# Two top-4 mixture-of-experts passes around a grouped-query attention stage

A Trainium2 kernel in raw Bass, and a series of changes to it. Each change is traced through the code, then its result is given.

The kernel keeps 1024 tokens of 256 channels in `x_res` as eight tiles of 128 and runs `ffn(0)`, an attention stage and `ffn(1)`. In each pass the vector engine gives every token four slots, and GpSimd scatters the token rows into `xg_dram`, where each of 16 experts owns `CAP` = 1152 rows and pad rows stand behind its tokens. The sync queue reads 47 tiles of 128 rows back, the tensor, scalar and vector engines apply the expert weights, and GpSimd adds the results with accumulating DMAs into three buffers `acc_dram[f]`. The sync queue then loads those sums, and the vector engine adds them to `x_res`. Counting semaphores order the engines: a DMA adds 16 on completion and a compute instruction adds 1.

## The inputs

The reference program's inputs, by name, type and shape:

~~~text
L0_attn_x: float32 [1, 1024, 256]
L0_attn_Wq: float32 [256, 256]
L0_attn_bq: float32 [256]
L0_attn_Wk: float32 [256, 64]
L0_attn_bk: float32 [64]
L0_attn_Wv: float32 [256, 64]
L0_attn_bv: float32 [64]
L0_attn_Wo: float32 [256, 256]
L0_attn_bo: float32 [256]
L0_ffn_gate_w: float32 [16, 256]
L0_ffn_sgate_w: float32 [1, 256]
L0_ffn_w13: float32 [16, 352, 256]
L0_ffn_w2: float32 [16, 256, 176]
L0_ffn_shared_gate_up_w: float32 [1408, 256]
L0_ffn_shared_down_w: float32 [256, 704]
~~~

## The kernel

This version passes the check below. Parts that the changes do not touch are left out, as marked.

~~~python
import concourse.bass as bass
from concourse import mybir
from contextlib import ExitStack
F32, F16, BF16, I32 = mybir.dt.float32, mybir.dt.float16, mybir.dt.bfloat16, mybir.dt.int32
ALU, ACT, AX = mybir.AluOpType, mybir.ActivationFunctionType, mybir.AxisListType
P = 128
T, D = 1024, 256
TT = T // P
KC = D // P
NE, FE, FS = 16, 176, 704
TOPK = 4
FEXP = NE * FE
MX = FEXP // P
MT = -(-(FEXP + FS) // P)
FR = FEXP + FS - (MT - 1) * P
assert 2 * FR == P
NS = MT - MX
NX = T * 4 // P + NE - 1
FB = FE - P
WGU = 2 * KC * FE
WE_N = 2 * WGU + 4 * D
OFF_A, OFF_B = 2 * WGU, 2 * WGU + 2 * D
NST = 4
CAP = T + P
XR = D + NE + 16
PACK = 6
NG_E = 4
WC = 3 * D
NG = NE + 1
NC = 2
CH = T // NC
TPC = TT // NC
NP = TT // 2
NH, NKV, HD = 32, 8, 8
GQ = NH // NKV
QW, KW = NH * HD, NKV * HD
QKV = QW + 2 * KW
ROW = 32
GLO = P // ROW
GHI = NKV // GLO
EPS = 1e-5
WS = 64.0
NEG = -1.0e30
SCALE = HD ** -0.5
RING = 3
NA = 3
ORDER = (0, 1, 3, 4, 7, 6, 5, 2)
PLAN = ("111b1c0001b1c000000d0b13b000d00c0130b300d0000300300b30000b30220b000d0020300030d0300030300030022c0030"
# ... lines 49 to 61 left out
UH = NH // GHI
NROT = 4
LN_TILES = (TPC, 2)
LOW_POOL = (0, 1, 2, 3, 4, 5)
OUT_DVE = (3, 6)
LN_BASE = (0, 2, 6)
RINGED = ("pj", "kx", "q1", "m", "q2", "f1", "f2b", "f3")
# ... lines 69 to 75 left out
def attention_schedule():
    PE, DVE, ACTE, POOL = range(4)
# ... lines 78 to 131 left out
def staging_jobs():
    jobs = [("S", s) for s in range(NS)]
    for g, pairs in enumerate(((0, 2, 4), (6, 8, 10), (12, 14, 16), (18, 20))):
        jobs += [("P", m) for m in pairs] + [("A", g), ("B", g)]
    return jobs + [("Q", k) for k in range(KC)] + [("V", 0)]
# ... lines 137 to 144 left out
def build(nc, x_in, w_in, gate_in, qkvo_in, bias_in, rope_in, ident_in, mask_in, out):
    ctx = ExitStack()
    with ctx:
        def sb(name, shape, dt):
            return ctx.enter_context(nc.sbuf_tensor(name, shape, dt))
        def sem(name):
            return ctx.enter_context(nc.semaphore(name))
        psum = ctx.enter_context(nc.psum_tensor("psum", [P, 8 * 512], F32))
        bank = [psum[:, 512 * i:512 * (i + 1)] for i in range(8)]
        xg_dram = nc.dram_tensor("xg_dram", (NE * CAP + P, XR), F32).ap()
        acc_dram = [[nc.dram_tensor(f"acc_dram{f}{a}", (T + P, D), F32).ap() for a in range(NA)] for f in range(2)]
# ... lines 156 to 203 left out
        vals = sb("vals", [P, TT, NKV, 32], F32)
        early = vals[:, :, :, :].rearrange("p t g n -> p (t g n)")[:, 0:(TOPK - 1) * XR]
        early_f = early.rearrange("p (i n) -> p i n", n=XR)
        early_i = early.bitcast(I32).rearrange("p (i n) -> p i n", n=XR)
        early_h = early.bitcast(F16).rearrange("p (i n) -> p i n", n=2 * XR)
        pad_sb = sb("pad_sb", [P, XR], F32)
        pad_f = pad_sb[:, :]
        rot_a = sb("rot_a", [P, NROT, QW + KW], F32)
        maskf = rot_a[:, 0, 0:P]
# ... lines 213 to 222 left out
        whose = oT[:, :, :].rearrange("p a n -> p (a n)")[:, 0:(NX + 1) * NE].rearrange("p (i e) -> p i e", e=NE)
        tab_f = oT[0:1, 1, 256:496].rearrange("p (a n) -> p a n", a=5)
        o_rs = sb("o_rs", [P, 2, GQ, GLO], F32)
        o_tok = sb("o_tok", [P, D], F32)
        slot = o_tok[:, 0:32].bitcast(I32).rearrange("p (t k) -> p t k", t=TT)
        tab_e = o_tok[0:1, 32:32 + (NX + 1) // PACK].bitcast(I32)
        tab_r = o_tok[0:1, 80:128].bitcast(I32)
        tab_p = o_tok[0:1, 128:144].bitcast(I32)
        o_hl = sb("o_hl", [P, 2, D], F16)
        oTT = sb("oTT", [P, 2, KC, P], F16)
        st = sb("st", [P, TT, 6], F32)
        mv = sb("mv", [P, TT, 2], F32)
        sd = sb("sd", [P, TT], F32)
        rs = sb("rs", [P, TT], F32)
        lg = sb("lg", [P, TT, NG], F32)
        mx = sb("mx", [P, TT], F32)
        ex = sb("ex", [P, TT, NG], F32)
        zeros2 = ex[:, :, :].rearrange("p t n -> p (t n)")[:, 0:P]
        den = sb("den", [P, TT, 2], F32)
        rden = sb("rden", [P, TT, 2], F32)
        pr = sb("pr", [P, TT, NE + TOPK], F32)
        top = sb("top", [P, TT, 8], F32)
        rest = sb("rest", [P, TT, NE + TOPK], F32)
        coef = sb("coef", [P, 4], F32)
        add_to = sb("add_to", [P, 8], I32)
        coef_of = sb("coef_of", [P, NE], F32)
        ones = sb("ones", [P, P], F16)
        below = sb("below", [P, P], F16)
        e_row = sb("e_row", [P, NE], F32)
        step128 = sb("step128", [P, TT], F32)
# ... lines 253 to 276 left out
        s_sel = sem("s_sel")
        s_rank = sem("s_rank")
        s_rank_read = sem("s_rank_read")
        s_slot = sem("s_slot")
        s_tab = sem("s_tab")
        s_pad_src = sem("s_pad_src")
        s_tab_p = sem("s_tab_p")
        s_zero = [sem(f"s_zero{f}") for f in range(2)]
        s_token = sem("s_token")
        s_coef = sem("s_coef")
        s_scat = [sem(f"s_scat{i}") for i in range(TOPK)]
        s_pad = sem("s_pad")
        s_gu = [sem(f"s_gu{c}") for c in range(NC)]
        s_sg = [sem(f"s_sg{c}") for c in range(NC)]
        s_v = [sem(f"s_v{c}") for c in range(NC)]
        s_hhi = [sem(f"s_hhi{c}") for c in range(NC)]
        s_hlo = [sem(f"s_hlo{c}") for c in range(NC)]
        s_y = [sem(f"s_y{c}") for c in range(NC)]
        s_shared = sem("s_shared")
        s_xg = [sem(f"s_xg{i}") for i in range(8)]
        s_xgp = sem("s_xgp")
        s_xgT = sem("s_xgT")
        s_gue = sem("s_gue")
        s_sge = sem("s_sge")
        s_he = sem("s_he")
        s_hhie = sem("s_hhie")
        s_hloe = sem("s_hloe")
        s_hp = sem("s_hp")
        s_hTe = sem("s_hTe")
        s_ye = sem("s_ye")
        s_ysb = sem("s_ysb")
        s_add = [sem(f"s_add{i}") for i in range(NA)]
        s_acc_first = [sem(f"s_acc_first{g}") for g in range(NP)]
        s_acc_next = [sem(f"s_acc_next{g}") for g in range(NP)]
        s_acc = [sem(f"s_acc{g}") for g in range(NP)]
        s_zero_src = sem("s_zero_src")
        s_w_zero = sem("s_w_zero")
        s_hagain = sem("s_hagain")
        s_comb = sem("s_comb")
        s_ident = sem("s_ident")
        s_out = sem("s_out")
        s_ready = sem("s_ready")
        s_swap = sem("s_swap")
        s_rot = sem("s_rot")
        s_qkhi = sem("s_qkhi")
        s_qklo = sem("s_qklo")
        s_fill = [sem(f"s_fill{i}") for i in range(RING)]
        s_free = [sem(f"s_free{i}") for i in range(RING)]
# ... lines 325 to 333 left out
        N_CONST, N_LATE = 2 * 16, (2 + GLO) * 16
# ... lines 335 to 344 left out
        def filled(eng, e):
            eng.wait_ge(s_fill[turn[e] % RING], turn[e] // RING + 1)
            return ring_bank[turn[e] % RING]
        def taken(eng, e):
            eng.wait_ge(s_free[turn[e] % RING], turn[e] // RING + 1)
        def lows_up_to(p):
            own = p in LOW_POOL
            return s_xl[0 if own else 1], 2 * TPC + sum((q in LOW_POOL) == own for q in range(p + 1))
        def transposed_out(eng, p):
            if p in OUT_DVE:
                eng.wait_ge(s_xTd, sum(q in OUT_DVE for q in range(p + 1)))
            else:
                eng.wait_ge(s_xT, 2 * TT + sum(q not in OUT_DVE for q in range(p + 1)))
        def free_of(e):
            return s_free[turn[e] % RING]
        def tile_rows(n, kind):
            s = n % NX
            rows, first = {F32: (row_f, early_f), F16: (row_h, early_h), I32: (row_i, early_i)}[kind]
            return first[:, s, :] if s < TOPK - 1 else rows[:, n % 8, :]
        def adds_up_to(n):
            return 16 * (n // NA + 1)
        def loads_up_to(j):
            return j // NST + 1
        def job_parts(j, part):
# ... lines 369 to 376 left out
            if kind == "P":
# ... lines 378 to 383 left out
                return out
            off = OFF_A if kind == "A" else OFF_B
            at = [(0, P)] if kind == "A" else [(64, FB)] if part else [(0, 64), (64, FB)]
            return [(W_ex[r:r + rows, NG_E * i:NG_E * (i + 1), off + part * D:off + (part + 1) * D],
                     src[0:rows].rearrange("p (e n) -> p e n", e=NG_E)) for r, rows in at]
        def jobs_of_position(s, c):
            counts = (1, 1, 1, 2, 2, 2, 2, 2, 2, 2, 2, 1)
            first = 1 + sum(counts[:2 * s + c])
            return range(first, first + counts[2 * s + c])
# ... lines 393 to 396 left out
        def load_job(eng, j):
# ... lines 398 to 405 left out
            elif kind == "P":
                eng.dma_start(to.rearrange("p (m n) -> p m n", m=2),
                              w_in[i:i + 2, :, 0:2 * D].rearrange("m p n -> p m n")).then_inc(done, 16)
            else:
                rows = w_rows[NG_E * i * FE:NG_E * (i + 1) * FE, :].rearrange("(e f) n -> f e n", e=NG_E)
                to = to.rearrange("p (e n) -> p e n", e=NG_E)
                if kind == "A":
                    eng.dma_start(to, rows[0:P]).then_inc(done, 16)
                else:
                    eng.dma_start(to[0:FB], rows[P:FE]).then_inc(done, 16)
        @block.sync
        def _(sp):
            def load_tokens(f, s):
                n = f * NX + s
                if s == 0:
                    sp.wait_ge(s_tab, f + 1)
                    sp.wait_ge(s_pad, 16 * (NE * (f + 1) + 1))
                if s < TOPK:
                    sp.wait_ge(s_scat[TOPK - 1 - s], 16 * TT * (f + 1))
                if n >= 8:
                    sp.wait_ge(s_xgp, n - 7)
                    sp.wait_ge(s_coef, n - 7)
                r = sp.value_load(tab_r[0:1, s:s + 1], min_val=0, max_val=NE * CAP)
                sp.dma_start(tile_rows(n, F32), xg_dram[bass.ds(r, P), :]).then_inc(s_xg[n % 8], 16)
            def fill_pads(f):
                if f == 0:
                    sp.wait_ge(s_pad_src, 1)
                    sp.dma_start(xg_dram[NE * CAP:NE * CAP + P, :], pad_f).then_inc(s_pad, 16)
                sp.wait_ge(s_tab_p, f + 1)
                for e in range(NE):
                    r = sp.value_load(tab_p[0:1, e:e + 1], min_val=0, max_val=NE * CAP - P)
                    sp.dma_start(xg_dram[bass.ds(r, P), :], pad_f).then_inc(s_pad, 16)
            def clear_first(a):
                sp.dma_start(acc_dram[0][a].rearrange("(t p) d -> p t d", p=P),
                             zeros.unsqueeze(1).to_broadcast([P, TT + 1, D])).then_inc(s_zero[0], 16)
            def clear_second(i):
                a, half = i // 2, slice(i % 2 * P, (i % 2 + 1) * P)
                sp.dma_start(acc_dram[1][a][:, half].rearrange("(t p) d -> p t d", p=P),
                             zeros2.unsqueeze(1).to_broadcast([P, TT + 1, P])).then_inc(s_zero[1], 16)
            def load_sums(f):
                last = f * NX + NX - 1
                sp.wait_ge(s_ye, last + 1)
                for i, n in enumerate((last - 2, last - 1, last)):
                    sp.wait_ge(s_add[n % NA], adds_up_to(n))
                    done = (s_acc_first, s_acc_next, s_acc)[i]
                    for g in range(NP):
                        rows = acc_dram[f][n % NA][g * 2 * P:(g + 1) * 2 * P, :].rearrange("(t p) d -> p t d", p=P)
                        sp.dma_start(acc[(2, 0, 1)[i]][:, 2 * g:2 * g + 2, :], rows).then_inc(done[g], 16)
            xv = x_in.rearrange("(t p) d -> t p d", p=P)
            for t in range(TT):
                sp.dma_start(x_res[:, t, :], xv[t]).then_inc(s_x[t], 16)
                if t == TPC - 1:
                    sp.dma_start(ident[:], ident_in).then_inc(s_const, 16)
                    sp.dma_start(gate_f[:], gate_in).then_inc(s_const, 16)
                if t >= TT - 2:
                    load_job(sp, t - TT + 2)
            for j in range(2, NST):
                load_job(sp, j)
            sp.dma_start(maskf, mask_in[:, 0, :]).then_inc(s_late, 16)
            for gl in range(GLO):
                sp.dma_start(mask_rows_f[ROW * gl:ROW * (gl + 1)],
                             mask_in[:, 0, :].rearrange("(b q) n -> q b n", q=ROW)).then_inc(s_late, 16)
            sp.dma_start(rope[:], rope_in).then_inc(s_late, 16)
            fill_pads(0)
            ov = out.rearrange("(t p) d -> p t d", p=P)
            for f in range(2):
                if f:
                    sp.wait_ge(s_zero_src, 1)
                    for e in range(NE):
                        sp.wait_ge(s_m, max(e, 1))
                        if e < 2 * NA:
                            clear_second(e)
                    fill_pads(f)
                for s in range(NX):
                    load_tokens(f, s)
                    if f == 0 and 3 <= s < 3 + NA:
                        clear_first(s - 3)
                load_sums(f)
            for g in range(NP):
                pair = slice(2 * g, 2 * g + 2)
                sp.wait_ge(s_comb, NP + g + 1)
                sp.dma_start(ov[:, pair, :], x_res[:, pair, :]).then_inc(s_out, 16)
            sp.wait_ge(s_out, 16 * NP)
        @block.gpsimd
        def _(pool):
            def constants():
                nc.gpsimd.iota(e_row[:], pattern=[[CAP, NE]], base=1, channel_multiplier=0,
                               allow_small_or_imprecise_dtypes=True)
                nc.gpsimd.iota(step128[:], pattern=[[P, TT]], base=0, channel_multiplier=0,
                               allow_small_or_imprecise_dtypes=True)
                nc.gpsimd.iota(index[:], pattern=[[1, NX + 1]], base=0, channel_multiplier=0,
                               allow_small_or_imprecise_dtypes=True)
                for j in range(PACK):
                    nc.gpsimd.memset(place[:, j:j + 1], float(NE ** j))
                nc.gpsimd.memset(ones[:], 1.0)
                nc.gpsimd.memset(zeros, 0.0).then_inc(s_pool, 1)
                pool.wait_ge(s_pool, 1)
                nc.gpsimd.affine_select(out=below[:], in_=ones[:], pattern=[[1, P]], compare_op=ALU.is_gt, fill=0.0,
                                        base=0, channel_multiplier=-1).then_inc(s_iota, 1)
            def attention_tiles(s):
                if s == 18:
                    pool.wait_ge(s_wlo, len(jobs))
                    nc.gpsimd.memset(kT[:, 0:NKV // 2, :].rearrange("p g n -> p (g n)").bitcast(F32), 0.0)
                elif s == 24:
                    nc.gpsimd.memset(kT[:, NKV // 2:NKV, :].rearrange("p g n -> p (g n)").bitcast(F32), 0.0)
                elif s == 28:
                    nc.gpsimd.memset(kaug[:], 0.0)
                    nc.gpsimd.memset(vals[:], 0.0).then_inc(s_pool, 1)
                elif s == 30:
                    nc.gpsimd.memset(zeros2, 0.0).then_inc(s_zero_src, 1)
                elif s == 32:
                    pool.wait_ge(s_pool, 2)
                    nc.gpsimd.memset(kaug[:, :, :, 24:26], -1.0)
                    nc.gpsimd.memset(vals[:, :, :, HD:HD + 1], 1.0).then_inc(s_ready, 1)
            def pad_rows():
                nc.gpsimd.memset(pad_f[:, 0:D + NE], 0.0)
                nc.gpsimd.iota(pad_f[:, D + NE:XR].bitcast(I32), pattern=[[0, XR - D - NE]], base=T,
                               channel_multiplier=1).then_inc(s_pad_src, 1)
            def token_numbers():
                nc.gpsimd.iota(token, pattern=[[P, TT], [0, XR - D - NE]], base=0,
                               channel_multiplier=1).then_inc(s_token, 1)
            def low_parts(r):
                for t in range(TPC):
                    if r == 1 and t == 2:
                        pool.wait_ge(s_comb, NP)
                        nc.gpsimd.memset(qaug[:, :, :, 24:32], 0.0).then_inc(s_ready, 1)
                    pool.wait_ge(s_xh, r * TT + t + 1)
                    nc.gpsimd.tensor_tensor(x_hl[:, t, 1, :], xn[:, t, :], x_hl[:, t, 0, :],
                                            ALU.subtract).then_inc(s_xl[0], 1)
            def scatter(f):
                pool.wait_ge(s_token, f + 1)
                pool.wait_ge(s_slot, f + 1)
                for h in range(2):
                    pool.wait_ge(s_xl[h], low_done[h] if f else TPC)
                for k in reversed(range(TOPK)):
                    for t in range(TT):
                        nc.gpsimd.indirect_dma_start(
                            xg_dram, bass.IndirectOffsetOnAxis(ap=slot[:, t, k:k + 1], axis=0),
                            row_f[:, t, :], None).then_inc(s_scat[k], 16)
            def add_up(f, s):
                n = f * NX + s
                pool.wait_ge(s_ysb, n + 1)
                if s == 0:
                    pool.wait_ge(s_zero[f], 32 * NA if f else 16 * NA)
                if n >= NA:
                    pool.wait_ge(s_add[n % NA], adds_up_to(n - NA))
                nc.gpsimd.indirect_dma_start(
                    acc_dram[f][n % NA], bass.IndirectOffsetOnAxis(ap=add_to[:, n % 8:n % 8 + 1], axis=0),
                    y_sb[:, n % 4, :], None, compute_op=ALU.add).then_inc(s_add[n % NA], 16)
            constants()
            token_numbers()
            pad_rows()
            nc.gpsimd.memset(W_ex[:, :, OFF_B + D:WE_N].bitcast(F32), 0.0).then_inc(s_w_zero, 1)
            low_parts(0)
            scatter(0)
            for s in range(NX):
# ... lines 562 to 565 left out
            for kind, p in pool_events:
                if kind == "mx":
                    u, t, h = p, ORDER[p // 2], slice(UH * (p % 2), UH * (p % 2 + 1))
                    m_all = m_part[:, h, 0]
                    if t >= 4:
                        wholes += 1
                        pool.wait_ge(s_whole, wholes)
                    else:
                        taken(pool, last_m[u])
                    nc.gpsimd.tensor_copy(qaug[:, t, h, 24], m_all).then_inc(s_mhi, 1)
                    highs += 1
                    pool.wait_ge(s_mhi, highs)
                    nc.gpsimd.tensor_tensor(qaug[:, t, h, 25], m_all, qaug[:, t, h, 24], ALU.subtract).then_inc(s_m, 1)
                elif kind == "f2a":
                    pool.wait_ge(s_ohi, p + 1)
                    nc.gpsimd.tensor_tensor(o_hl[:, 1], o_tok[:], o_hl[:, 0], ALU.subtract).then_inc(s_olo, 1)
                else:
                    pool.wait_ge(s_xh, 2 * TT + p + 1)
                    nc.gpsimd.tensor_tensor(x_hl[:, ORDER[p], 1, :], xn[:, ORDER[p], :], x_hl[:, ORDER[p], 0, :],
                                            ALU.subtract).then_inc(s_xl[0], 1)
            token_numbers()
# ... lines 587 to 590 left out
        def _(act):
# ... lines 592 to 601 left out
                def deviation(g):
                    act.wait_ge(s_var, LN_BASE[r] + g + 1)
                    part = slice(g * LN_TILES[r], (g + 1) * LN_TILES[r])
                    nc.scalar.activation(sd[:, part], mv[:, part, 1], ACT.Sqrt).then_inc(s_sd, 1)
                def high_part(t):
                    act.wait_ge(s_xn, r * TT + t + 1)
                    nc.scalar.activation(x_hl[:, t, 0, :], xn[:, t, :], ACT.Copy).then_inc(s_xh, 1)
                def evacuate(t):
                    act.wait_ge(s_xps, r * TT + t + 1)
                    ps = bank[t % 4][:, 0:256].bitcast(F16).rearrange("p (a k n) -> p a k n", a=2, k=KC)
                    nc.scalar.activation(xT[:, :, :, t * P:(t + 1) * P], ps, ACT.Copy).then_inc(s_xT, 1)
# ... lines 613 to 629 left out
            def silu(f, s, c):
                n, rows = f * NS + s, FR if s == NS - 1 else P
                act.wait_ge(s_gu[c], n + 1)
                if n >= 1:
# ... lines 634 to 636 left out
            def high(f, s, c):
                n, rows = f * NS + s, FR if s == NS - 1 else P
                act.wait_ge(s_v[c], n + 1)
                if n >= 2:
# ... lines 641 to 643 left out
            def tokens_out(n):
                act.wait_ge(s_xgp, n + 1)
                if n >= 2:
                    act.wait_ge(s_gue, n - 1)
                nc.scalar.activation(xgT[:, n % 2, :], x_bank[n % 2][:, 0:256].bitcast(F16),
                                     ACT.Copy).then_inc(s_xgT, 1)
            def silu_expert(n):
                act.wait_ge(s_gue, n + 1)
                if n >= 2:
                    act.wait_ge(s_he, n - 1)
                nc.scalar.activation(sg_e[:, n % 2, :], gu_bank[n % 2][:, 0:FE], ACT.Silu,
                                     scale=1.0 / WS).then_inc(s_sge, 1)
            def high_expert(n):
                act.wait_ge(s_he, n + 1)
                if n >= 2:
                    act.wait_ge(s_hp, n - 1)
                nc.scalar.activation(h_hi[:, n % 2], h_e[:, n % 2, :], ACT.Copy).then_inc(s_hhie, 1)
                nc.scalar.activation(h_again[:, n % 2], h_e[:, n % 2, P:FE], ACT.Copy).then_inc(s_hagain, 1)
            def ffn(f):
                act.wait_ge(s_d, f + 1)
                if f:
                    act.wait_ge(s_zero[1], 32 * NA)
                nc.scalar.activation(ex[:], lg[:], ACT.Exp).then_inc(s_ex, 1)
                for s in range(NS):
                    for c in range(NC):
                        silu(f, s, c)
                        if f == 0:
                            for j in jobs_of_position(s, c):
                                weights_high(j)
                        high(f, s, c)
                for s in range(-1, NX + 2):
                    n = f * NX + s
                    if s + 1 < NX:
                        tokens_out(n + 1)
                    if 0 <= s < NX:
                        silu_expert(n)
                    if 0 <= s < NX:
                        high_expert(n)
                    if f == 0 and s in job_of_tile:
                        weights_high(job_of_tile[s])
# ... lines 684 to 686 left out
            for e in act_events:
                kind, t = e[0], e[1]
                if kind == "sp":
                    act.wait_ge(s_rot, t + 1)
                    if t == 0:
                        act.wait_ge(s_ready, 2)
                    q = rot_a[:, t % NROT, 0:QW].rearrange("p (h d) -> p h d", d=HD).unsqueeze(2)
                    k = rot_a[:, t % NROT, QW:QW + KW].rearrange("p (h d) -> p h d", d=HD).unsqueeze(2)
                    nc.scalar.activation(qaug[:, t].rearrange("p h (a d) -> p h a d", d=HD)[:, :, 0:4:2, :],
                                         q.to_broadcast([P, NH, 2, HD]), ACT.Copy)
                    nc.scalar.activation(kaug[:, t].rearrange("p h (a d) -> p h a d", d=HD)[:, :, 0:2, :],
                                         k.to_broadcast([P, NKV, 2, HD]), ACT.Copy).then_inc(s_qkhi, 1)
                elif kind == "kx":
                    ps = filled(act, e)[:, 0:P].bitcast(F16).rearrange("p (a n) -> p a n", a=GHI)
                    for g in range(GLO):
                        rows = slice(ROW * g, ROW * (g + 1))
                        ins = nc.scalar.activation(kT[rows, g:NKV:GLO, t * P:(t + 1) * P], ps[rows], ACT.Copy)
                    ins.then_inc(free_of(e), 1)
# ... lines 705 to 747 left out
        def _(dve):
            chain = [0]
            def link(ins):
                chain[0] += 1
                ins.then_inc(s_dve, 1)
                dve.wait_ge(s_dve, chain[0])
            def layer_norm(r):
                size = LN_TILES[r]
                def statistics(g):
# ... lines 757 to 767 left out
                    var = mv[:, g * size:(g + 1) * size, 1]
                    nc.vector.tensor_scalar(var, var, EPS, None, ALU.add).then_inc(s_var, 1)
                def normalise(t):
                    if t % size == 0:
# ... lines 772 to 777 left out
                def low_part(t):
                    dve.wait_ge(s_xh, r * TT + t + 1)
                    nc.vector.tensor_tensor(x_hl[:, t, 1, :], xn[:, t, :], x_hl[:, t, 0, :],
                                            ALU.subtract).then_inc(s_xl[1], 1)
# ... lines 782 to 808 left out
            def router(f):
# ... lines 810 to 818 left out
                nc.vector.tensor_reduce(den[:, :, 0:1], ex[:, :, 0:NE], axis=AX.X, op=ALU.add)
                link(nc.vector.tensor_scalar(den[:, :, 1:2], ex[:, :, NE:NG], 1.0, None, ALU.add))
                link(nc.vector.reciprocal(rden[:], den[:]))
                link(nc.vector.tensor_tensor(pr[:, :, 0:NE], ex[:, :, 0:NE],
                                             rden[:, :, 0:1].to_broadcast([P, TT, NE]), ALU.mult))
                for t in range(TT):
                    ins = nc.vector.max(top[:, t, :], pr[:, t, :])
                link(ins)
                link(nc.vector.memset(top[:, :, TOPK:8], -1.0))
                for t in range(TT):
                    ins = nc.vector.match_replace(out=rest[:, t, :], in_to_replace=top[:, t, :],
# ... lines 830 to 837 left out
            def chosen(keys, offset):
                at = rank[:, 0:TT * NE].rearrange("p (t e) -> p t e", t=TT)
                link(nc.vector.tensor_tensor(keys, at, offset.unsqueeze(1).to_broadcast([P, TT, NE]), ALU.add))
                link(nc.vector.scalar_tensor_tensor(out=keys, in0=rest[:, :, 0:NE], scalar=0.0, in1=keys,
                                                    op0=ALU.is_lt, op1=ALU.mult))
            def slots(f):
# ... lines 844 to 847 left out
                if f == 0:
                    dve.wait_ge(s_iota, 1)
                chosen(key, e_row[:])
                for t in range(TT):
                    ins = nc.vector.max(key8[:, t, :], key[:, t, :])
                link(ins)
                nc.vector.tensor_scalar(slot[:], key8[:, :, 0:TOPK], -1.0, None, ALU.add).then_inc(s_slot, 1)
            def tables(f, piece):
                count, nx = rank[:, TT * NE:(TT + 1) * NE], NX + 1
                numbers = index[:].unsqueeze(2).to_broadcast([P, nx, NE])
                if piece == 1:
                    link(nc.vector.tensor_scalar(tab_f[:, 3, 0:NE], e_row[0:1], -1.0, None, ALU.add))
                    nc.vector.tensor_tensor(tab_p, tab_f[:, 3, 0:NE], count[0:1], ALU.add).then_inc(s_tab_p, 1)
                    link(nc.vector.tensor_tensor(over, count.unsqueeze(2).to_broadcast([P, NE, TT]),
                                                 step128[:].unsqueeze(1).to_broadcast([P, NE, TT]), ALU.is_gt))
                    link(nc.vector.tensor_reduce(tiles_e, over, axis=AX.X, op=ALU.add))
                    link(nc.vector.tensor_scalar(tiles_e, tiles_e, 1.0, None, ALU.max))
                    link(nc.vector.tensor_tensor_scan(ends, ones[:, 0:NE], tiles_e, 0.0, ALU.mult, ALU.add))
                    link(nc.vector.tensor_tensor(starts, ends, tiles_e, ALU.subtract))
                elif piece == 2:
                    nc.vector.tensor_tensor(past, numbers, ends.unsqueeze(1).to_broadcast([P, nx, NE]), ALU.is_ge)
                    link(nc.vector.tensor_tensor(begun, numbers, starts.unsqueeze(1).to_broadcast([P, nx, NE]),
                                                 ALU.is_ge))
                elif piece == 3:
                    link(nc.vector.tensor_tensor(whose, begun, past, ALU.subtract))
                    nc.vector.tensor_reduce(tab_f[:, 4, 0:nx], past[0:1], axis=AX.X, op=ALU.add)
                    link(nc.vector.tensor_tensor(begun[0:1], past[0:1],
                                                 tiles_e[0:1].unsqueeze(1).to_broadcast([1, nx, NE]), ALU.mult))
                else:
                    nc.vector.tensor_reduce(tab_f[:, 1, 0:nx], begun[0:1], axis=AX.X, op=ALU.add)
                    link(nc.vector.tensor_scalar(tab_f[:, 0, 0:nx], tab_f[:, 4, 0:nx], NE - 1.0, None, ALU.min))
                    numbers = tab_f[:, 0, 0:nx].rearrange("p (i j) -> p i j", j=PACK)
                    link(nc.vector.tensor_tensor(numbers, numbers, place[0:1].unsqueeze(1)
                                                 .to_broadcast([1, nx // PACK, PACK]), ALU.mult))
                    link(nc.vector.tensor_reduce(tab_f[:, 3, 0:nx // PACK], numbers, axis=AX.X, op=ALU.add))
                    nc.vector.tensor_copy(tab_e, tab_f[:, 3, 0:nx // PACK])
                    link(nc.vector.tensor_scalar(tab_f[:, 2, 0:nx], index[0:1], ends[0:1, NE - 1:NE], float(P),
                                                 ALU.is_lt, ALU.mult))
                    link(nc.vector.tensor_tensor(tab_f[:, 1, 0:nx], index[0:1], tab_f[:, 1, 0:nx], ALU.subtract))
                    link(nc.vector.tensor_tensor(tab_f[:, 1, 0:nx], tab_f[:, 1, 0:nx], tab_f[:, 2, 0:nx], ALU.mult))
                    nc.vector.scalar_tensor_tensor(out=tab_r, in0=tab_f[:, 4, 0:nx], scalar=float(CAP),
                                                   in1=tab_f[:, 1, 0:nx], op0=ALU.mult, op1=ALU.add).then_inc(s_tab, 1)
            def weights_low(j):
                dve.wait_ge(s_whi, j + 1)
# ... lines 892 to 897 left out
            def gated(f, s, c):
                n, rows = f * NS + s, FR if s == NS - 1 else P
                up = bank[c][FR:P, :] if s == NS - 1 else bank[2 + c][:, :]
                dve.wait_ge(s_sg[c], n + 1)
# ... lines 902 to 911 left out
            def shared_out(f, t):
                dve.wait_ge(s_y[t // TPC], (f + 1) * NS)
                nc.vector.scalar_tensor_tensor(out=x_res[:, t, :], in0=bank[4 + t // 2][:, (t % 2) * D:(t % 2 + 1) * D],
                                               scalar=rden[:, t, 1:2], in1=x_res[:, t, :], op0=ALU.mult,
                                               op1=ALU.add).then_inc(s_shared, 1)
            def gated_expert(n):
                dve.wait_ge(s_sge, n + 1)
# ... lines 919 to 922 left out
            def hidden_out(n):
                dve.wait_ge(s_hp, n + 1)
                if n >= 2:
                    dve.wait_ge(s_ye, n - 1)
                nc.vector.tensor_copy(hTe[:, n % 2, :], h_bank[n % 2][:, 0:192].bitcast(F16)).then_inc(s_hTe, 1)
            def low_expert(n):
                dve.wait_ge(s_hhie, n + 1)
                nc.vector.tensor_tensor(h_lo[:, n % 2], h_e[:, n % 2, :], h_hi[:, n % 2],
                                        ALU.subtract).then_inc(s_hloe, 1)
            def coefficient(f, s):
                n = f * NX + s
                dve.wait_ge(s_xg[n % 8], 16 * (n // 8 + 1))
                if n >= 8:
                    dve.wait_ge(s_add[(n - 8) % NA], adds_up_to(n - 8))
                nc.vector.tensor_copy(add_to[:, n % 8:n % 8 + 1], tile_rows(n, I32)[:, D + NE:D + NE + 1])
                nc.vector.scalar_tensor_tensor(out=coef_of[:], in0=tile_rows(n, F32)[:, D:D + NE], scalar=1.0,
                                               in1=whose[:, s, :], op0=ALU.mult, op1=ALU.mult,
                                               accum_out=coef[:, n % 4:n % 4 + 1]).then_inc(s_coef, 1)
            def result_out(n):
                dve.wait_ge(s_ye, n + 1)
                dve.wait_ge(s_coef, n + 1)
                if n >= 4:
                    dve.wait_ge(s_add[(n - 4) % NA], adds_up_to(n - 4))
                nc.vector.tensor_scalar(y_sb[:, n % 4, :], y_bank[n % 2][:, 0:D], coef[:, n % 4:n % 4 + 1], None,
                                        ALU.mult).then_inc(s_ysb, 1)
            def add_first(f, g):
                pair = slice(2 * g, 2 * g + 2)
                dve.wait_ge(s_acc_first[g], 16 * (f + 1))
                link(nc.vector.tensor_tensor(x_res[:, pair, :], x_res[:, pair, :], acc[2][:, pair, :], ALU.add))
            def add_next(f, g):
                pair = slice(2 * g, 2 * g + 2)
                dve.wait_ge(s_acc_next[g], 16 * (f + 1))
                link(nc.vector.tensor_tensor(x_res[:, pair, :], x_res[:, pair, :], acc[0][:, pair, :], ALU.add))
            def combine(f, g):
                pair = slice(2 * g, 2 * g + 2)
                dve.wait_ge(s_acc[g], 16 * (f + 1))
                nc.vector.tensor_tensor(x_res[:, pair, :], x_res[:, pair, :], acc[1][:, pair, :],
                                        ALU.add).then_inc(s_comb, 1)
            def ffn(f):
                router(f)
                for s in range(NS):
                    for c in range(NC):
                        gated(f, s, c)
                        if (s, c) == (0, 0):
                            slots(f)
                        if f == 0:
                            for j in jobs_of_position(s, c):
                                weights_low(j)
                        low(f, s, c)
                    if 1 <= s <= 4:
                        tables(f, s)
                    if s == 1:
                        if f == 0:
                            dve.wait_ge(s_late, N_LATE)
                            nc.vector.tensor_copy(identb[:], ident[:])
                            nc.vector.tensor_copy(maskb[:], maskf)
                for t in range(TT):
                    shared_out(f, t)
                dve.wait_ge(s_shared, (f + 1) * TT)
                link(nc.vector.memset(h_hl[:, :, 192 + FE:448], 0.0))
                for s in range(NX + 2):
                    n = f * NX + s
                    if s < NX:
                        coefficient(f, s)
                        gated_expert(n)
                    if 1 <= s < NX + 1:
                        hidden_out(n - 1)
                    if s < NX:
                        low_expert(n)
                    if s >= 2:
                        result_out(n - 2)
                    if f == 0 and s in job_of_tile:
                        weights_low(job_of_tile[s])
                for g in range(NP):
                    add_first(f, g)
                for g in range(NP):
                    add_next(f, g)
# ... lines 1000 to 1008 left out
            for e in dve_events:
                kind, t = e[0], e[1]
                if kind == "va":
# ... lines 1012 to 1020 left out
                    if t:
                        link(ins)
                        var = mv[:, :, 1] if t == 1 else mv[:, ORDER[-1]:ORDER[-1] + 1, 1]
                        nc.vector.tensor_scalar(var, var, EPS, None, ALU.add).then_inc(s_var, 1)
                elif kind == "sd":
                    dve.wait_ge(s_sd, LN_BASE[2] + t + 1)
# ... lines 1027 to 1042 left out
                elif kind == "pj":
# ... lines 1044 to 1067 left out
                    dve.wait_ge(s_swap, t + 1)
                    nc.vector.tensor_tensor(ra, ra, rot_b[:, :], ALU.add).then_inc(s_rot, 1)
                elif kind == "sp":
                    dve.wait_ge(s_rot, t + 1)
# ... lines 1072 to 1102 left out
                elif kind == "f3":
                    ps = filled(dve, e)
                    t = ORDER[t]
                    nc.vector.scalar_tensor_tensor(out=x_res[:, t, :], in0=ps[:, 0:D], scalar=1.0 / WS,
                                                   in1=x_res[:, t, :], op0=ALU.mult,
                                                   op1=ALU.add).then_inc(free_of(e), 1)
            ffn(1)
            for g in range(NP):
# ... lines 1111 to 1193 left out
                def rows(part, off, parts=P):
                    at = off + part * D
                    return W_ex[0:parts, bass.ds(e, 1), at:at + D].rearrange("p o n -> p (o n)")
# ... lines 1197 to 1203 left out
            def logits(t):
                return split_product(bank[6][:, t * NG:(t + 1) * NG],
                                     lambda a, k: xT[:, a, k, t * P:(t + 1) * P],
                                     lambda b, k: gate_h[:, b, k, :], KC)
            def ffn(f):
                if f == 0:
                    pe.wait_ge(s_glo, 1)
                    for t in range(TT):
                        pe.wait_ge(s_xT, t + 1)
                        ins = logits(t)
                    ins.then_inc(s_lg, 1)
                for c in range(NC):
                    gate_up(f, 0, c)
                pe.wait_ge(s_sel, f + 1)
                if f == 0:
                    pe.wait_ge(s_iota, 1)
                every = (TT + 1) * NE
                nc.tensor.matmul(bank[7][:, 0:every], below[:], sel[:].rearrange("p t e -> p (t e)"),
                                 start=True, stop=False, skip_group_check=True)
                for t in range(TT):
                    later = TT - t
                    ins = nc.tensor.matmul(
                        bank[7][:, (t + 1) * NE:every].rearrange("p (t e) -> p t e", e=NE), ones[:],
                        sel[:, t, :].unsqueeze(1).to_broadcast([P, later, NE]),
                        start=False, stop=t == TT - 1, skip_group_check=True)
                ins.then_inc(s_rank, 1)
                for s in range(1, NS):
                    for c in range(NC):
                        gate_up(f, s, c)
                        if s == 1 and c == 0:
                            pe.wait_ge(s_rank_read, f + 1)
                        down(f, s - 1, c)
                for c in range(NC):
                    down(f, NS - 1, c)
                pe.wait_ge(s_tab, f + 1)
                expert, packed = {}, None
                for s in range(-1, NX + 2):
                    n = f * NX + s
                    if s + 1 < NX:
                        tokens(n + 1)
                    if 0 <= s < NX:
                        expert_gate_up(f, s, expert[s])
                    if s + 1 < NX:
                        i, j = divmod(s + 1, PACK)
                        if j == 0:
                            packed = pe.value_load(tab_e[0:1, i:i + 1], min_val=0, max_val=NE ** PACK - 1)
                        expert[s + 1] = pe.snap((packed >> 4 * j) & NE - 1)
                    if s >= 2:
                        if s == 2:
                            pe.wait_ge(s_shared, (f + 1) * TT)
                        expert_down(f, s - 2, expert.pop(s - 2))
                    if 1 <= s < NX + 1:
                        if s == 1:
                            pe.wait_ge(s_shared, f * TT + TPC)
                        hidden(n - 1)
# ... lines 1259 to 1408 left out
def program_and_arrays(np, bacc, x, Wq, bq, Wk, bk, Wv, bv, Wo, bo, gate_w, sgate_w, w13, w2, sgu, sdn):
# ... lines 1410 to 1412 left out
    def lhs(rows):
        full = np.zeros((MT * P, D), f32)
        full[:len(rows)] = rows
        return full.reshape(MT, P, KC, P).transpose(0, 3, 2, 1).reshape(MT, P, D)
# ... lines 1417 to 1430 left out
    sign = np.tile(np.array([-1.0, 1.0], f32), HD // 2)
# ... lines 1432 to 1439 left out
    aps = [nc.dram_tensor(k, a.shape, F32, kind="ExternalInput").ap() for k, a in arrays.items()]
    out = nc.dram_tensor("out_dram", (T, D), F32, kind="ExternalOutput").ap()
# ... lines 1442 to 1444 left out
~~~

## The check

Each version is built for the chip and then run in the instruction-level simulator with its race detector on. The run must end, and the outputs must be finite and agree with the reference within bounds. A version can fail by a data race (a PSUM bank conflict among them), a semaphore race, a deadlock, NaN or inf, wrong values, a read of memory that it has not written, or a refusal by the build. The simulator fills memory that was never written with NaN and refuses most reads of bytes that still belong to an earlier tile.

## Change 1, to the kernel above

~~~diff
--- before.py
+++ after.py
@@ -286,6 +286,7 @@
         s_coef = sem("s_coef")
         s_scat = [sem(f"s_scat{i}") for i in range(TOPK)]
         s_pad = sem("s_pad")
+        s_laid = sem("s_laid")
         s_gu = [sem(f"s_gu{c}") for c in range(NC)]
         s_sg = [sem(f"s_sg{c}") for c in range(NC)]
         s_v = [sem(f"s_v{c}") for c in range(NC)]
@@ -419,7 +420,7 @@
                 n = f * NX + s
                 if s == 0:
                     sp.wait_ge(s_tab, f + 1)
-                    sp.wait_ge(s_pad, 16 * (NE * (f + 1) + 1))
+                    sp.wait_ge(s_pad, 16 * (NE + 1))
                 if s < TOPK:
                     sp.wait_ge(s_scat[TOPK - 1 - s], 16 * TT * (f + 1))
                 if n >= 8:
@@ -427,14 +428,16 @@
                     sp.wait_ge(s_coef, n - 7)
                 r = sp.value_load(tab_r[0:1, s:s + 1], min_val=0, max_val=NE * CAP)
                 sp.dma_start(tile_rows(n, F32), xg_dram[bass.ds(r, P), :]).then_inc(s_xg[n % 8], 16)
-            def fill_pads(f):
-                if f == 0:
-                    sp.wait_ge(s_pad_src, 1)
-                    sp.dma_start(xg_dram[NE * CAP:NE * CAP + P, :], pad_f).then_inc(s_pad, 16)
-                sp.wait_ge(s_tab_p, f + 1)
+            def fill_pads():
+                sp.wait_ge(s_pad_src, 1)
+                sp.dma_start(xg_dram[NE * CAP:NE * CAP + P, :], pad_f).then_inc(s_pad, 16)
+                sp.wait_ge(s_tab_p, 1)
                 for e in range(NE):
                     r = sp.value_load(tab_p[0:1, e:e + 1], min_val=0, max_val=NE * CAP - P)
                     sp.dma_start(xg_dram[bass.ds(r, P), :], pad_f).then_inc(s_pad, 16)
+            def lay_pads(e):
+                sp.dma_start(xg_dram[e * CAP:(e + 1) * CAP, :].rearrange("(j p) d -> p j d", p=P),
+                             pad_f.unsqueeze(1).to_broadcast([P, CAP // P, XR])).then_inc(s_laid, 16)
             def clear_first(a):
                 sp.dma_start(acc_dram[0][a].rearrange("(t p) d -> p t d", p=P),
                              zeros.unsqueeze(1).to_broadcast([P, TT + 1, D])).then_inc(s_zero[0], 16)
@@ -466,7 +469,7 @@
                 sp.dma_start(mask_rows_f[ROW * gl:ROW * (gl + 1)],
                              mask_in[:, 0, :].rearrange("(b q) n -> q b n", q=ROW)).then_inc(s_late, 16)
             sp.dma_start(rope[:], rope_in).then_inc(s_late, 16)
-            fill_pads(0)
+            fill_pads()
             ov = out.rearrange("(t p) d -> p t d", p=P)
             for f in range(2):
                 if f:
@@ -475,7 +478,7 @@
                         sp.wait_ge(s_m, max(e, 1))
                         if e < 2 * NA:
                             clear_second(e)
-                    fill_pads(f)
+                        lay_pads(e)
                 for s in range(NX):
                     load_tokens(f, s)
                     if f == 0 and 3 <= s < 3 + NA:
@@ -537,6 +540,8 @@
                 pool.wait_ge(s_slot, f + 1)
                 for h in range(2):
                     pool.wait_ge(s_xl[h], low_done[h] if f else TPC)
+                if f:
+                    pool.wait_ge(s_laid, 16 * NE)
                 for k in reversed(range(TOPK)):
                     for t in range(TT):
                         nc.gpsimd.indirect_dma_start(
~~~

The change replaces the second pass's pad fill after the token counts with `lay_pads`, which writes `pad_f` over every expert's whole region of `xg_dram` before the scatter. Two things are to be checked: whether every `lay_pads` write has landed before second-pass `scatter` and `load_tokens` touch those rows, and whether all first-pass accesses to `xg_dram` have finished before `lay_pads` overwrites them.

Each `lay_pads(e)` writes the 1152 rows of one expert as nine blocks of 128 and adds 16 to `s_laid`, so the 16 calls reach 256. In the second pass `scatter` runs `pool.wait_ge(s_laid, 16 * NE)`, the full 256, ahead of its first indirect DMA. `load_tokens(1, 0)` waits for `s_scat[3]` at `16 * TT * (f + 1)` = 256, of which the first pass supplies 128. Reaching 256 needs second-pass scatters, themselves issued behind `s_laid`. All pads have therefore landed before either one touches a row.

In the first pass the sync queue waits for `s_pad` at 272, which is 17 fills, and for all four `s_scat` at 128, eight scatters each. A read n raises `s_xg`; `coefficient` waits for it and raises `s_coef`; `result_out` waits for that and raises `s_ysb`; `add_up` waits for that and raises `s_add`. `load_sums(0)` waits for `s_add` at 240, 256 and 256, which is 15 + 16 + 16 = 47 adds, hence 47 finished reads. These waits precede `lay_pads` on the sync engine, so no first-pass access to `xg_dram` is in flight.

Verdict: it passes the check.

Result: the version passed the check.

## Change 2, to the kernel above

~~~diff
--- before.py
+++ after.py
@@ -419,7 +419,7 @@
                 n = f * NX + s
                 if s == 0:
                     sp.wait_ge(s_tab, f + 1)
-                    sp.wait_ge(s_pad, 16 * (NE * (f + 1) + 1))
+                    sp.wait_ge(s_pad, 16 * (NE + 1))
                 if s < TOPK:
                     sp.wait_ge(s_scat[TOPK - 1 - s], 16 * TT * (f + 1))
                 if n >= 8:
~~~

The change makes `load_tokens` wait for `s_pad` to reach `16 * (NE + 1)` in both passes, where the threshold used to grow with `f`. Two things are to be checked: whether every pad row written by `fill_pads(1)` has landed before a second-pass `load_tokens` reads it, and whether `16 * (NE + 1)` counts all first-pass increments of `s_pad`.

`fill_pads(1)` issues 16 DMAs on the sync queue. Each writes 128 rows of `pad_f` at the row in `tab_p`, just past one expert's tokens, and together they take `s_pad` from 272 to 528. `load_tokens(1, 0)` now waits for `16 * (NE + 1)` = 272, a value reached in the first pass. Its `s_tab` and `s_scat` waits follow `tables` and `scatter`, and neither waits for `s_pad`. For n = 47 to 54, `s_xgp` and `s_coef` are needed at 40 to 47, which the first 47 tiles supply.

Sharing the queue does not help: the Trainium skill's page "DMA: Bandwidth & Descriptors" says a DMA that reads an earlier DMA's bytes needs a wait on that DMA's completion semaphore. Unless expert 0's tokens fill their last tile exactly, that tile thus reads `xg_dram` rows that the first of the 16 fills may still be writing.

`fill_pads(0)` issues one DMA under `if f == 0` plus 16 more, and 17 × 16 is 272. The threshold counts every first-pass increment and no second-pass one, so the second pass races.

Verdict: it fails with a data race.

Result: the version failed with a data race.

~~~text
RaceCondition: Single-core race (core 0)
READ(xg_dram) without proper synchronization with prior op WRITE(xg_dram) that updates s_pad to 288, but this READ only waited on s_pad >= 272. Both are SDMA packets (numbered per (queue, engine) ring, over the whole run, in the order their producers registered them): prior is packets on HWDGE queue of SP (qSPDynamicHW) engines 0,1,2,3,4,5,6,7,8,9,10,11,12,13,14,15 (#105 on engine 0); current is packets on HWDGE queue of SP (qSPDynamicHW) engines 0,1,2,3,4,5,6,7,8,9,10,11,12,13,14,15 (#122 on engine 0): the two DMAs spray these bytes over their engines differently (or the simulator does not kn [cut]
[cut]
~~~

## Change 3, on top of change 1

~~~diff
--- before.py
+++ after.py
@@ -310,7 +310,6 @@
         s_acc_first = [sem(f"s_acc_first{g}") for g in range(NP)]
         s_acc_next = [sem(f"s_acc_next{g}") for g in range(NP)]
         s_acc = [sem(f"s_acc{g}") for g in range(NP)]
-        s_zero_src = sem("s_zero_src")
         s_w_zero = sem("s_w_zero")
         s_hagain = sem("s_hagain")
         s_comb = sem("s_comb")
@@ -442,9 +441,10 @@
                 sp.dma_start(acc_dram[0][a].rearrange("(t p) d -> p t d", p=P),
                              zeros.unsqueeze(1).to_broadcast([P, TT + 1, D])).then_inc(s_zero[0], 16)
             def clear_second(i):
-                a, half = i // 2, slice(i % 2 * P, (i % 2 + 1) * P)
-                sp.dma_start(acc_dram[1][a][:, half].rearrange("(t p) d -> p t d", p=P),
-                             zeros2.unsqueeze(1).to_broadcast([P, TT + 1, P])).then_inc(s_zero[1], 16)
+                a, c = divmod(i, 3)
+                sp.wait_ge(s_scat[TOPK - 1 - a], 32 * TT)
+                sp.dma_start(acc_dram[1][a].rearrange("(c t p) d -> c p t d", c=3, p=P)[c],
+                             pad_f[:, 0:D].unsqueeze(1).to_broadcast([P, (TT + 1) // 3, D])).then_inc(s_zero[1], 16)
             def load_sums(f):
                 last = f * NX + NX - 1
                 sp.wait_ge(s_ye, last + 1)
@@ -473,12 +473,11 @@
             ov = out.rearrange("(t p) d -> p t d", p=P)
             for f in range(2):
                 if f:
-                    sp.wait_ge(s_zero_src, 1)
                     for e in range(NE):
                         sp.wait_ge(s_m, max(e, 1))
-                        if e < 2 * NA:
-                            clear_second(e)
                         lay_pads(e)
+                    for i in range(3 * NA):
+                        clear_second(i)
                 for s in range(NX):
                     load_tokens(f, s)
                     if f == 0 and 3 <= s < 3 + NA:
@@ -514,8 +513,6 @@
                 elif s == 28:
                     nc.gpsimd.memset(kaug[:], 0.0)
                     nc.gpsimd.memset(vals[:], 0.0).then_inc(s_pool, 1)
-                elif s == 30:
-                    nc.gpsimd.memset(zeros2, 0.0).then_inc(s_zero_src, 1)
                 elif s == 32:
                     pool.wait_ge(s_pool, 2)
                     nc.gpsimd.memset(kaug[:, :, :, 24:26], -1.0)
@@ -551,7 +548,7 @@
                 n = f * NX + s
                 pool.wait_ge(s_ysb, n + 1)
                 if s == 0:
-                    pool.wait_ge(s_zero[f], 32 * NA if f else 16 * NA)
+                    pool.wait_ge(s_zero[f], 48 * NA if f else 16 * NA)
                 if n >= NA:
                     pool.wait_ge(s_add[n % NA], adds_up_to(n - NA))
                 nc.gpsimd.indirect_dma_start(
@@ -666,8 +663,6 @@
                 nc.scalar.activation(h_again[:, n % 2], h_e[:, n % 2, P:FE], ACT.Copy).then_inc(s_hagain, 1)
             def ffn(f):
                 act.wait_ge(s_d, f + 1)
-                if f:
-                    act.wait_ge(s_zero[1], 32 * NA)
                 nc.scalar.activation(ex[:], lg[:], ACT.Exp).then_inc(s_ex, 1)
                 for s in range(NS):
                     for c in range(NC):
@@ -862,7 +857,8 @@
                 numbers = index[:].unsqueeze(2).to_broadcast([P, nx, NE])
                 if piece == 1:
                     link(nc.vector.tensor_scalar(tab_f[:, 3, 0:NE], e_row[0:1], -1.0, None, ALU.add))
-                    nc.vector.tensor_tensor(tab_p, tab_f[:, 3, 0:NE], count[0:1], ALU.add).then_inc(s_tab_p, 1)
+                    if f == 0:
+                        nc.vector.tensor_tensor(tab_p, tab_f[:, 3, 0:NE], count[0:1], ALU.add).then_inc(s_tab_p, 1)
                     link(nc.vector.tensor_tensor(over, count.unsqueeze(2).to_broadcast([P, NE, TT]),
                                                  step128[:].unsqueeze(1).to_broadcast([P, NE, TT]), ALU.is_gt))
                     link(nc.vector.tensor_reduce(tiles_e, over, axis=AX.X, op=ALU.add))
~~~

The change clears `acc_dram[1]` from `pad_f` in nine DMAs gated by `s_scat`, drops the `zeros2` memset with its waits, and computes `tab_p` in the first pass only. Two things are to be checked: whether the nine `clear_second` writes cover `acc_dram[1]` with zeros and land before `add_up` accumulates, and whether the `s_scat` waits can always be met at that point of the sync queue.

Each `acc_dram[1][a]` has 1152 rows, and `"(c t p) d -> c p t d"` with `c=3` cuts it into three blocks of 384 rows by 256 columns. `divmod(i, 3)` over nine values of `i` names each block of the three buffers once. The source `pad_f[:, 0:D]` lies inside the 272 columns that `pad_rows` sets to 0.0, and `fill_pads` already waited for `s_pad_src`. Nine DMAs add 144 to `s_zero[1]`, which is `48 * NA`, and `add_up(1, 0)` waits for exactly that. The zeros are complete before any accumulation.

`clear_second` needs `s_scat[3]`, `s_scat[2]` and `s_scat[1]` at 256, eight scatters in each pass. `scatter(1)` waits for `s_laid` at 256, whose 16 DMAs precede the clears on the sync queue, and for `s_slot` at 2. The vector engine runs `slots(1)` before any `coefficient(1, s)` needs a later load. The `ACT.Exp` that feeds its router no longer waits for `s_zero[1]`, so no circle closes, and no DMA reads `ex` any more. `s_tab_p` is awaited only at 1, which the first pass supplies.

Verdict: it passes the check.

Result: the version passed the check.
